# Deformable-convolution block: deeper gather and pair-sum rings, and the offset convolution spread over the taps in parts

A Trainium2 kernel in raw Bass, reviewed for correctness before it was run.

## The reference

~~~python
import numpy as np
import jax
import jax.numpy as jnp
def _softmax(x, axis=-1):
    return jax.nn.softmax(x, axis=axis)
def _gelu(x):
    return jax.nn.gelu(x, approximate=True)
def _silu(x):
    return jax.nn.silu(x)
def _sigmoid(x):
    return jax.nn.sigmoid(x)
def _layernorm(x, axis=-1, eps=1e-5):
    m = jnp.mean(x, axis=axis, keepdims=True)
    v = jnp.var(x, axis=axis, keepdims=True)
    return (x - m) / jnp.sqrt(v + eps)
def _scatter_add(tgt, idx, src, axis=0):
    return tgt.at[idx].add(src)
def _segment_sum(src, seg, n):
    return jax.ops.segment_sum(src, seg, n)
kernel_name = 'mk_conv_preact_d2_conv_nchw128_68fb1d'
def setup_inputs(seed: int = 0):
    np.random.seed(seed)
    _w = jnp.asarray
    def _rec_inputs():
        import jax
        import jax.numpy as jnp
        _gk = jax.random.key(seed)
        x = 7.22e-05 + 1 * jax.random.normal(jax.random.fold_in(_gk, 1), (4, 128, 128, 128), jnp.float32)
        return x
    x = _rec_inputs()
    def _L0_conv_setup():
        import jax, jax.numpy as jnp
        import numpy as np
        DIM, D_STATE, D_CONV, EXPAND = (128, 16, 4, 2)
        D_INNER = EXPAND * DIM
        DT_RANK = (DIM + 15) // 16
        def _mamba(xn, W_in, conv_w, conv_b, W_xproj, W_dt, b_dt, A_log, D, W_out):
            Bsz, L, _ = xn.shape
            d_inner, d_conv = conv_w.shape
            d_state = A_log.shape[1]
            dt_rank = W_dt.shape[1]
            xz = xn @ W_in.T
            xin, z = jnp.split(xz, 2, axis=-1)
            xc = jnp.swapaxes(xin, 1, 2)
            xc = jax.lax.conv_general_dilated(xc, conv_w[:, None, :], window_strides=(1,), padding=[(d_conv - 1, 0)], feature_group_count=d_inner)
            xc = xc + conv_b[None, :, None]
            u = jax.nn.silu(jnp.swapaxes(xc, 1, 2))
            x_dbl = u @ W_xproj.T
            dt, Bm, Cm = jnp.split(x_dbl, [dt_rank, dt_rank + d_state], axis=-1)
            delta = jax.nn.softplus(dt @ W_dt.T + b_dt)
            A = -jnp.exp(A_log)
            def step(h, xs):
                d_t, B_t, C_t, u_t = xs
                dA = jnp.exp(d_t[..., None] * A)
                h = dA * h + (d_t * u_t)[..., None] * B_t[:, None, :]
                y = jnp.einsum('bdn,bn->bd', h, C_t)
                return (h, y)
            xs = (jnp.swapaxes(delta, 0, 1), jnp.swapaxes(Bm, 0, 1), jnp.swapaxes(Cm, 0, 1), jnp.swapaxes(u, 0, 1))
            h0 = jnp.zeros((Bsz, d_inner, d_state), delta.dtype)
            _, ys = jax.lax.scan(step, h0, xs)
            y = jnp.swapaxes(ys, 0, 1) + u * D
            y = y * jax.nn.silu(z)
            return y @ W_out.T
        key = jax.random.key(seed)
        ks = jax.random.split(key, 8)
        B, H, W = (4, 128, 128)
        x = jax.random.normal(ks[0], (B, DIM, H, W), dtype=jnp.float32)
        W_in = jax.random.normal(ks[1], (2 * D_INNER, DIM)) / np.sqrt(DIM)
        conv_w = jax.random.normal(ks[2], (D_INNER, D_CONV)) / np.sqrt(D_CONV)
        conv_b = jnp.zeros((D_INNER,), jnp.float32)
        W_xproj = jax.random.normal(ks[3], (DT_RANK + 2 * D_STATE, D_INNER)) / np.sqrt(D_INNER)
        W_dt = jax.random.normal(ks[4], (D_INNER, DT_RANK)) / np.sqrt(DT_RANK)
        b_dt = jax.random.normal(ks[5], (D_INNER,)) * 0.1
        A_log = jnp.log(jnp.tile(jnp.arange(1, D_STATE + 1, dtype=jnp.float32), (D_INNER, 1)))
        Dskip = jnp.ones((D_INNER,), jnp.float32)
        W_out = jax.random.normal(ks[6], (DIM, D_INNER)) / np.sqrt(D_INNER)
        return {'x': x, 'ln_w': jnp.ones((DIM,), jnp.float32), 'ln_b': jnp.zeros((DIM,), jnp.float32), 'W_in': W_in, 'conv_w': conv_w, 'conv_b': conv_b, 'W_xproj': W_xproj, 'W_dt': W_dt, 'b_dt': b_dt, 'A_log': A_log, 'D': Dskip, 'W_out': W_out}
    _L0_conv_all = _L0_conv_setup()
    _L0_conv_in = {k: v for k, v in _L0_conv_all.items() if k in ('ln_w', 'ln_b', 'W_in', 'conv_w', 'conv_b', 'W_xproj', 'W_dt', 'b_dt', 'A_log', 'D', 'W_out', )}
    del _L0_conv_all
    def _L1_conv_setup():
        import jax, jax.numpy as jnp
        import numpy as np
        KH, KW = (3, 3)
        SH, SW = (1, 1)
        PH, PW = (1, 1)
        DH, DW = (1, 1)
        DG = 1
        def _conv(x, w):
            return jax.lax.conv_general_dilated(x, w, window_strides=(SH, SW), padding=((PH, PH), (PW, PW)), rhs_dilation=(DH, DW), dimension_numbers=('NCHW', 'OIHW', 'NCHW'))
        def _deform_im2col(data_im, offset, mask):
            B, C, H, W = data_im.shape
            K = KH * KW
            Ho, Wo = (offset.shape[2], offset.shape[3])
            Cg = C // DG
            off = offset.reshape(B, DG, K, 2, Ho, Wo)
            off_y, off_x = (off[:, :, :, 0], off[:, :, :, 1])
            msk = mask.reshape(B, DG, 1, K, Ho, Wo)
            gi = jnp.repeat(jnp.arange(KH), KW)
            gj = jnp.tile(jnp.arange(KW), KH)
            base_y = (jnp.arange(Ho) * SH - PH)[None, :] + (gi * DH)[:, None]
            base_x = (jnp.arange(Wo) * SW - PW)[None, :] + (gj * DW)[:, None]
            y = base_y[None, None, :, :, None].astype(off_y.dtype) + off_y
            x = base_x[None, None, :, None, :].astype(off_x.dtype) + off_x
            y0 = jnp.floor(y)
            x0 = jnp.floor(x)
            ly = y - y0
            lx = x - x0
            y0i = y0.astype(jnp.int32)
            x0i = x0.astype(jnp.int32)
            y1i = y0i + 1
            x1i = x0i + 1
            flat = data_im.reshape(B, DG, Cg, H * W)
            def gather(yi, xi):
                valid = (yi >= 0) & (yi < H) & (xi >= 0) & (xi < W)
                idx = jnp.clip(yi, 0, H - 1) * W + jnp.clip(xi, 0, W - 1)
                idxf = idx.reshape(B, DG, 1, -1)
                g = jnp.take_along_axis(flat, jnp.broadcast_to(idxf, (B, DG, Cg, idxf.shape[-1])), axis=-1)
                g = g.reshape(B, DG, Cg, K, Ho, Wo)
                return g * valid[:, :, None].astype(g.dtype)
            w00 = ((1 - ly) * (1 - lx))[:, :, None]
            w01 = ((1 - ly) * lx)[:, :, None]
            w10 = (ly * (1 - lx))[:, :, None]
            w11 = (ly * lx)[:, :, None]
            val = w00 * gather(y0i, x0i) + w01 * gather(y0i, x1i) + w10 * gather(y1i, x0i) + w11 * gather(y1i, x1i)
            val = val * msk
            return val.reshape(B, C * K, Ho, Wo)
        key = jax.random.key(seed)
        k1, k2, k3, k4 = jax.random.split(key, 4)
        B, C, H, W = (8, 128, 64, 64)
        Cout = 128
        data_im = jax.random.normal(k1, (B, C, H, W), dtype=jnp.float32)
        weight = jax.random.normal(k2, (Cout, C * KH * KW), dtype=jnp.float32) * (2.0 / (C * KH * KW)) ** 0.5
        offset_w = jax.random.normal(k3, (2 * DG * KH * KW, C, KH, KW), dtype=jnp.float32) * 0.1
        mask_w = jax.random.normal(k4, (DG * KH * KW, C, KH, KW), dtype=jnp.float32) * 0.1
        return {'data_im': data_im, 'weight': weight, 'offset_w': offset_w, 'mask_w': mask_w}
    _L1_conv_all = _L1_conv_setup()
    _L1_conv_in = {k: v for k, v in _L1_conv_all.items() if k in ('weight', 'offset_w', 'mask_w', )}
    del _L1_conv_all
    return {
        "x": x,
        "L0_conv_ln_w": _L0_conv_in["ln_w"],
        "L0_conv_ln_b": _L0_conv_in["ln_b"],
        "L0_conv_W_in": _L0_conv_in["W_in"],
        "L0_conv_conv_w": _L0_conv_in["conv_w"],
        "L0_conv_conv_b": _L0_conv_in["conv_b"],
        "L0_conv_W_xproj": _L0_conv_in["W_xproj"],
        "L0_conv_W_dt": _L0_conv_in["W_dt"],
        "L0_conv_b_dt": _L0_conv_in["b_dt"],
        "L0_conv_A_log": _L0_conv_in["A_log"],
        "L0_conv_D": _L0_conv_in["D"],
        "L0_conv_W_out": _L0_conv_in["W_out"],
        "L1_conv_weight": _L1_conv_in["weight"],
        "L1_conv_offset_w": _L1_conv_in["offset_w"],
        "L1_conv_mask_w": _L1_conv_in["mask_w"],
    }
def reference(x, L0_conv_ln_w, L0_conv_ln_b, L0_conv_W_in, L0_conv_conv_w, L0_conv_conv_b, L0_conv_W_xproj, L0_conv_W_dt, L0_conv_b_dt, L0_conv_A_log, L0_conv_D, L0_conv_W_out, L1_conv_weight, L1_conv_offset_w, L1_conv_mask_w):
    import jax
    import jax.numpy as jnp
    def _L0_conv_ref(x, ln_w, ln_b, W_in, conv_w, conv_b, W_xproj, W_dt, b_dt, A_log, D, W_out):
        import jax, jax.numpy as jnp
        import numpy as np
        DIM, D_STATE, D_CONV, EXPAND = (128, 16, 4, 2)
        D_INNER = EXPAND * DIM
        DT_RANK = (DIM + 15) // 16
        def _mamba(xn, W_in, conv_w, conv_b, W_xproj, W_dt, b_dt, A_log, D, W_out):
            Bsz, L, _ = xn.shape
            d_inner, d_conv = conv_w.shape
            d_state = A_log.shape[1]
            dt_rank = W_dt.shape[1]
            xz = xn @ W_in.T
            xin, z = jnp.split(xz, 2, axis=-1)
            xc = jnp.swapaxes(xin, 1, 2)
            xc = jax.lax.conv_general_dilated(xc, conv_w[:, None, :], window_strides=(1,), padding=[(d_conv - 1, 0)], feature_group_count=d_inner)
            xc = xc + conv_b[None, :, None]
            u = jax.nn.silu(jnp.swapaxes(xc, 1, 2))
            x_dbl = u @ W_xproj.T
            dt, Bm, Cm = jnp.split(x_dbl, [dt_rank, dt_rank + d_state], axis=-1)
            delta = jax.nn.softplus(dt @ W_dt.T + b_dt)
            A = -jnp.exp(A_log)
            def step(h, xs):
                d_t, B_t, C_t, u_t = xs
                dA = jnp.exp(d_t[..., None] * A)
                h = dA * h + (d_t * u_t)[..., None] * B_t[:, None, :]
                y = jnp.einsum('bdn,bn->bd', h, C_t)
                return (h, y)
            xs = (jnp.swapaxes(delta, 0, 1), jnp.swapaxes(Bm, 0, 1), jnp.swapaxes(Cm, 0, 1), jnp.swapaxes(u, 0, 1))
            h0 = jnp.zeros((Bsz, d_inner, d_state), delta.dtype)
            _, ys = jax.lax.scan(step, h0, xs)
            y = jnp.swapaxes(ys, 0, 1) + u * D
            y = y * jax.nn.silu(z)
            return y @ W_out.T
        Bsz, d_model = x.shape[:2]
        img_dims = x.shape[2:]
        L = int(np.prod(img_dims))
        xf = jnp.swapaxes(x.reshape(Bsz, d_model, L), 1, 2)
        mu = jnp.mean(xf, axis=-1, keepdims=True)
        var = jnp.mean(jnp.square(xf - mu), axis=-1, keepdims=True)
        xn = (xf - mu) * jax.lax.rsqrt(var + 1e-05) * ln_w + ln_b
        y = _mamba(xn, W_in, conv_w, conv_b, W_xproj, W_dt, b_dt, A_log, D, W_out)
        return jnp.swapaxes(y, 1, 2).reshape(x.shape)
    def _L1_conv_ref(data_im, weight, offset_w, mask_w):
        import jax, jax.numpy as jnp
        import numpy as np
        KH, KW = (3, 3)
        SH, SW = (1, 1)
        PH, PW = (1, 1)
        DH, DW = (1, 1)
        DG = 1
        def _conv(x, w):
            return jax.lax.conv_general_dilated(x, w, window_strides=(SH, SW), padding=((PH, PH), (PW, PW)), rhs_dilation=(DH, DW), dimension_numbers=('NCHW', 'OIHW', 'NCHW'))
        def _deform_im2col(data_im, offset, mask):
            B, C, H, W = data_im.shape
            K = KH * KW
            Ho, Wo = (offset.shape[2], offset.shape[3])
            Cg = C // DG
            off = offset.reshape(B, DG, K, 2, Ho, Wo)
            off_y, off_x = (off[:, :, :, 0], off[:, :, :, 1])
            msk = mask.reshape(B, DG, 1, K, Ho, Wo)
            gi = jnp.repeat(jnp.arange(KH), KW)
            gj = jnp.tile(jnp.arange(KW), KH)
            base_y = (jnp.arange(Ho) * SH - PH)[None, :] + (gi * DH)[:, None]
            base_x = (jnp.arange(Wo) * SW - PW)[None, :] + (gj * DW)[:, None]
            y = base_y[None, None, :, :, None].astype(off_y.dtype) + off_y
            x = base_x[None, None, :, None, :].astype(off_x.dtype) + off_x
            y0 = jnp.floor(y)
            x0 = jnp.floor(x)
            ly = y - y0
            lx = x - x0
            y0i = y0.astype(jnp.int32)
            x0i = x0.astype(jnp.int32)
            y1i = y0i + 1
            x1i = x0i + 1
            flat = data_im.reshape(B, DG, Cg, H * W)
            def gather(yi, xi):
                valid = (yi >= 0) & (yi < H) & (xi >= 0) & (xi < W)
                idx = jnp.clip(yi, 0, H - 1) * W + jnp.clip(xi, 0, W - 1)
                idxf = idx.reshape(B, DG, 1, -1)
                g = jnp.take_along_axis(flat, jnp.broadcast_to(idxf, (B, DG, Cg, idxf.shape[-1])), axis=-1)
                g = g.reshape(B, DG, Cg, K, Ho, Wo)
                return g * valid[:, :, None].astype(g.dtype)
            w00 = ((1 - ly) * (1 - lx))[:, :, None]
            w01 = ((1 - ly) * lx)[:, :, None]
            w10 = (ly * (1 - lx))[:, :, None]
            w11 = (ly * lx)[:, :, None]
            val = w00 * gather(y0i, x0i) + w01 * gather(y0i, x1i) + w10 * gather(y1i, x0i) + w11 * gather(y1i, x1i)
            val = val * msk
            return val.reshape(B, C * K, Ho, Wo)
        offset = _conv(data_im, offset_w)
        mask = jax.nn.sigmoid(_conv(data_im, mask_w))
        col = _deform_im2col(data_im, offset, mask)
        out = jnp.einsum('op,bphw->bohw', weight, col)
        return out
    def _gn(v, G=32, eps=1e-5):
        B_, C_, H_, W_ = v.shape
        g = v.reshape(B_, G, C_ // G, H_, W_)
        m = jnp.mean(g, axis=(2, 3, 4), keepdims=True)
        s = jnp.var(g, axis=(2, 3, 4), keepdims=True)
        return ((g - m) / jnp.sqrt(s + eps)).reshape(v.shape)
    def _ln_c(v, eps=1e-6):
        m = jnp.mean(v, axis=1, keepdims=True)
        s = jnp.var(v, axis=1, keepdims=True)
        return (v - m) / jnp.sqrt(s + eps)
    def _ln_t(v, eps=1e-5):
        m = jnp.mean(v, axis=-1, keepdims=True)
        s = jnp.var(v, axis=-1, keepdims=True)
        return (v - m) / jnp.sqrt(s + eps)
    def _to_tokens(v):
        B_, C_, H_, W_ = v.shape
        return v.reshape(B_, C_, H_ * W_).transpose(0, 2, 1)
    def _from_tokens(t, like):
        B_, C_, H_, W_ = like.shape
        return t.transpose(0, 2, 1).reshape(B_, C_, H_, W_)
    x = x + _L0_conv_ref(_gn(x), L0_conv_ln_w, L0_conv_ln_b, L0_conv_W_in, L0_conv_conv_w, L0_conv_conv_b, L0_conv_W_xproj, L0_conv_W_dt, L0_conv_b_dt, L0_conv_A_log, L0_conv_D, L0_conv_W_out)
    x = x + _L1_conv_ref(_gn(x), L1_conv_weight, L1_conv_offset_w, L1_conv_mask_w)
    return x
_drawn_inputs = setup_inputs
def setup_inputs(seed=0):
    import zlib
    import numpy as np
    out = dict(_drawn_inputs(seed))
    spreads = {'L0_conv_ln_w': (1.0, 0.2),
     'L0_conv_ln_b': (0.0, 0.1),
     'L0_conv_conv_b': (0.0, 0.1),
     'L0_conv_D': (1.0, 0.2)}
    factors = {}
    for name, (base, spread) in spreads.items():
        noise = np.random.default_rng([zlib.crc32(name.encode()), seed]).standard_normal(out[name].shape)
        drawn = base * np.exp(spread * noise) if base else spread * noise
        out[name] = jnp.asarray(drawn.astype(out[name].dtype))
    for name, factor in factors.items():
        out[name] = (out[name] * factor).astype(out[name].dtype)
    return out
~~~

## The kernel before

This version passed the check below.

Parts that the change does not touch are left out, as marked.

~~~python
from contextlib import ExitStack
import numpy as np
import concourse.bass as bass
from concourse import mybir
F32 = mybir.dt.float32
I32 = mybir.dt.int32
U32 = mybir.dt.uint32
ALU = mybir.AluOpType
ACT = mybir.ActivationFunctionType
P = 128
NB, C, H, W = 4, 128, 128, 128
L = H * W
DI, NH = 256, 2
NS, R = 16, 8
KC = 4
XR = R + 2 * NS
T = 512
NJ = L // T
ROWS = T // W
GN = 4
NG = NS // GN
EPS = 1e-5
KK = 9
NO = 3 * KK
TW = W + 3
LO, HI = -2.0, 128.0
def wait(eng, sem, value):
    if not isinstance(value, int) or value > 0:
        eng.wait_ge(sem, value)
def build(nc, A, out):
    x_img = A["x"].rearrange("b c h w -> b c (h w)")
    out_img = out.rearrange("b c h w -> b c (h w)")
    x1_dram = nc.dram_tensor("x1_dram", (NB, C, L), F32).ap()
    bc_dram = nc.dram_tensor("bc_dram", (NB, 2, NS, T), F32).ap()
    g_dram = nc.dram_tensor("g_dram", (NB, C, (H + 2) * W), F32).ap()
    table = nc.dram_tensor("table", (NB * TW * TW, 4 * C), F32).ap()
    with ExitStack() as keep:
        def kept(name, shape, dt=F32):
            return keep.enter_context(nc.sbuf_tensor(name, shape, dt))
        K = {
# ... lines 41 to 47 left out
        with ExitStack() as layer0:
            def held(name, shape, dt=F32):
                return layer0.enter_context(nc.sbuf_tensor(name, shape, dt))
            M = {
# ... lines 52 to 69 left out
class Names:
    def __init__(self, nc, ctx):
        self.nc, self.ctx = nc, ctx
    def sem(self, name):
        return self.ctx.enter_context(self.nc.semaphore(name))
    def sb(self, name, shape, dt=F32):
        return self.ctx.enter_context(self.nc.sbuf_tensor(name, shape, dt))
    def ps(self, name, shape):
        return self.ctx.enter_context(self.nc.psum_tensor(name, shape, F32))
# ... lines 79 to 93 left out
def gn1_block(nc, A, x_img, K, M):
    XT = 4 * T
    with ExitStack() as ctx:
# ... lines 97 to 127 left out
        NL = L // XT
# ... lines 129 to 194 left out
def mamba_block(nc, x_img, x1_dram, bc_dram, K, M):
    RA, RD, RH, RP = 2, 2, 4, 4
    FS = 11
    with ExitStack() as ctx:
# ... lines 199 to 249 left out
        def px(j):
            return slice(j * T, (j + 1) * T) if isinstance(j, int) else bass.ds(j * T, T)
        def later(j, b, k):
            return (j + (b + k) // NB, (b + k) % NB) if (b + k) // NB else (j, b + k)
        def schedule(eng, prologue, iteration):
# ... lines 255 to 259 left out
        def _(sp):
            def load_x(j, b):
                sp.dma_start(xt[:, b, :], x_img[b, :, px(j)]).then_inc(x_loaded[b], 16)
            def move_bc(j, b):
                U = j * NB + b
# ... lines 265 to 274 left out
            def after_tail(j, b, last):
                U = j * NB + b
                sp.wait_ge(x1_added, U + 3)
                sp.dma_start(x1_dram[b, :, px(j)], xt[:, b, :]).then_inc(x1_stored[b], 16)
                if not last:
                    sp.wait_ge(x1_counted, U + 1)
                    sp.wait_ge(x1_stored[b], j * 16 + 16)
# ... lines 282 to 286 left out
            def iteration(j, last):
                for b in range(NB):
                    if b > 0:
                        after_tail(j, b - 1, last)
                    if not (last and b == NB - 1):
                        move_bc(*later(j, b, 1))
                after_tail(j, NB - 1, last)
                if last:
# ... lines 295 to 298 left out
        def _(act):
            def part_a(j, b, stage):
                V = j * NB + b
# ... lines 302 to 370 left out
            B_AT = {7: (0,), 10: (1,), 11: (2,), 12: (3, 4)}
            A_AT = {13: (0,), 15: (1,)}
            LATE_AT = {0: (2, 3), 1: (4, 5)}
            def iteration(j, last):
                for b in range(NB):
                    for m in range(NS):
# ... lines 377 to 380 left out
                        step(j, b, m)
                        if not (last and b == NB - 1):
                            for stage in LATE_AT.get(m, ()):
                                part_a(*later(j, b, 1), stage)
                            for stage in B_AT.get(m, ()):
                                part_b(*later(j, b, 1), stage)
                        if not (last and b >= NB - 2):
                            for stage in A_AT.get(m, ()):
                                part_a(*later(j, b, 2), stage)
                for m in range(NS - 2, NS):
                    keep(j, NB - 1, m)
            schedule(act, prologue, iteration)
        @block.gpsimd
        def _(pool):
            def step(j, b, m):
                U = j * NB + b
# ... lines 397 to 410 left out
            def iteration(j, last):
                for b in range(NB):
                    for m in range(NS):
                        step(j, b, m)
                    if not (last and b == NB - 1):
                        delta_u(*later(j, b, 1))
            schedule(pool, prologue, iteration)
        @block.tensor
        def _(pe):
# ... lines 420 to 454 left out
            def tail(j, b, bank_free):
                U = j * NB + b
# ... lines 457 to 475 left out
            B_AT = {2: (7,), 6: (8,), 8: (9, 10)}
            A_AT = {9: (0,), 11: (1,), 13: (2,), 14: (3,), 15: (4, 5)}
            def iteration(j, last):
                for b in range(NB):
                    U = j * NB + b
                    if not (last and b == NB - 1):
                        stage(*later(j, b, 1), 6)
                    if b > 0:
                        tail(j, b - 1, (act_front, (U + 1) * FS + (0 if last and b == NB - 1 else 7)))
                    for m in range(NS):
                        step(j, b, m)
                        if not (last and b == NB - 1):
                            for k in B_AT.get(m, ()):
                                stage(*later(j, b, 1), k)
                        if not (last and b >= NB - 2):
                            for k in A_AT.get(m, ()):
                                stage(*later(j, b, 2), k)
                U = j * NB + NB - 1
                tail(j, NB - 1, (x1_added, U + 2) if last else (act_front, (U + 2) * FS + 7))
            schedule(pe, prologue, iteration)
        @block.vector
        def _(dve):
            def norm(j, b):
                V = j * NB + b
# ... lines 500 to 506 left out
            def scan(j, b, m):
                idx = (j * NB + b) * NS + m
                dve.wait_ge(dA_ready, idx + 1)
                dve.wait_ge(dbu_made, idx + NS + 1)
                dve.wait_ge(h_kept, idx + 1)
                for h in range(NH):
                    last = dve.tensor_tensor_scan(hs[:, m % RH, h, :], dA[:, m % RA, h, :], dbu[:, m % RD, h, :],
                                                  carry[:, b, m, h:h + 1], ALU.mult, ALU.add)
                last.then_inc(scanned, 1)
            def times_c(j, b, m):
                U = j * NB + b
                if m % GN == 0:
                    dve.wait_ge(c_landed[m // GN], U * 16 + 16)
                dve.wait_ge(scanned, U * NS + m + 3)
                dve.wait_ge(p_used, U * NS + m + 1)
                dve.tensor_tensor(pr[:, m % RP, :, :], hs[:, m % RH, :, :], Cb[:, m:m + 1, :].to_broadcast([P, NH, T]),
                                  ALU.mult).then_inc(p_made, 1)
            def gate(j, b):
                U = j * NB + b
                dve.wait_ge(p_used, (U + 1) * NS + RP)
                for h in range(NH):
                    last = dve.scalar_tensor_tensor(out=yg[:, h, :], in0=u[:, b % 2, h, :], scalar=M["vecs"][:, h, 2:3],
                                                    in1=y[:, h, :], op0=ALU.mult, op1=ALU.add)
                last.then_inc(skipped, 1)
                dve.wait_ge(skipped, U + 1)
                dve.tensor_tensor(yg[:, :, :], yg[:, :, :], sz[:, b, :, :], ALU.mult).then_inc(gated, 1)
            def add_x(j, b):
                U = j * NB + b
                dve.wait_ge(wo_out, U + 1)
                dve.tensor_tensor(xt[:, b, :], xt[:, b, :], front[:, 1, :], ALU.add).then_inc(x1_added, 1)
                dve.wait_ge(x1_added, U + 3)
                dve.sem_inc(dve_pause, 1)
                where = slice(j * 6, j * 6 + 6) if isinstance(j, int) else bass.ds(j * 6, 6)
                dve.bn_stats(K["stats2"][:, b, where], xt[:, b, :]).then_inc(x1_counted, 1)
            def prologue():
                dve.sem_inc(scanned, 2)
                dve.sem_inc(p_made, NS)
                dve.sem_inc(p_used, RP)
                dve.sem_inc(gated, 1)
                dve.sem_inc(x1_added, 2)
                dve.memset(carry[:, :, :, :], 0.0).then_inc(init_done, 1)
                dve.memset(xin[:, :, :, 0:KC - 1], 0.0).then_inc(init_done, 1)
                dve.wait_ge(init_done, 2)
                norm(0, 0)
                deltas(0, 0)
                norm(0, 1)
            def iteration(j, last):
                for b in range(NB):
                    for m in range(NS):
                        scan(j, b, m)
                        if m > 0:
                            times_c(j, b, m - 1)
                        if m == 1 and b > 0:
                            gate(j, b - 1)
                        if m == 3 and b > 0:
                            add_x(j, b - 1)
                        if m == 13 and not (last and b == NB - 1):
                            deltas(*later(j, b, 1))
                        if m == 14 and not (last and b >= NB - 2):
                            norm(*later(j, b, 2))
                    times_c(j, b, NS - 1)
                gate(j, NB - 1)
                add_x(j, NB - 1)
            schedule(dve, prologue, iteration)
def gn2_block(nc, K, g_dram, table):
    FZ = 2 * TW * 4 * C // P
    with ExitStack() as ctx:
        n = Names(nc, ctx)
        mv = n.sb("gn2_mv", [P, NB, 2])
        tmp = n.sb("gn2_tmp", [P, 3, NB])
        zeros = n.sb("zeros", [P, FZ])
        psum = n.ps("gn2_psum", [P, T])
        zero_ready, zeroed = n.sem("zero_ready"), n.sem("zeroed")
        mv_ready, spread_ready = n.sem("gn2_mv_ready"), n.sem("gn2_spread_ready")
        mean_out, var_out, root_ready = n.sem("gn2_mean_out"), n.sem("gn2_var_out"), n.sem("gn2_root")
        chain = n.sem("gn2_chain")
        block = ctx.enter_context(nc.Block())
        rows = table.rearrange("(b y x) c -> b y (x c)", b=NB, y=TW)
        @block.sync
        def _(sp):
            sp.wait_ge(zero_ready, 1)
            count = 0
            for b in range(NB):
                for y in (0, TW - 2):
                    flat = rows[b, y:y + 2, :].rearrange("y (q f) -> (y q) f", q=P // 2)
                    sp.dma_start(flat, zeros[:, :]).then_inc(zeroed, 16)
                    count += 16
                for y in (0, H + 1):
                    sp.dma_start(g_dram[b, :, y * W:(y + 1) * W], zeros[:, 0:W]).then_inc(zeroed, 16)
                    count += 16
            sp.wait_ge(zeroed, count)
            for b in range(NB):
                for x in (0, TW - 2):
                    sp.dma_start(rows[b, 1:P + 1, x * 4 * C:(x + 2) * 4 * C], zeros[:, 0:8 * C]).then_inc(zeroed, 16)
                    count += 16
            sp.wait_ge(zeroed, count)
        @block.scalar
        def _(act):
            act.wait_ge(var_out, 1)
            nc.scalar.activation(tmp[:, 2, :], psum[:, NB:2 * NB], ACT.Sqrt, bias=K["eps"][:, :]).then_inc(root_ready, 1)
        @block.tensor
        def _(pe):
            affine_pe(pe, K, mv, psum, mv_ready, spread_ready, mean_out, var_out)
        @block.vector
        def _(dve):
            count = [0]
            def link(ins):
                count[0] += 1
                ins.then_inc(chain, 1)
                dve.wait_ge(chain, count[0])
            dve.memset(zeros[:, :], 0.0).then_inc(zero_ready, 1)
            for b in range(NB):
                last = dve.bn_aggr(mv[:, b, :], K["stats2"][:, b, :])
            last.then_inc(mv_ready, 1)
            affine_dve(dve, link, mv, psum, tmp, K["affine2"], mv_ready, spread_ready, mean_out, root_ready)
def table_block(nc, K, x1_dram, g_dram, table):
    with ExitStack() as ctx:
        n = Names(nc, ctx)
        xa = n.sb("x1_in", [P, 2, T])
        ga = n.sb("g_chan", [P, 2, T])
        gt = n.sb("g_pix", [P, 2, ROWS, C])
        tp = n.ps("g_turned", [P, 2, ROWS, C])
        loaded = [n.sem(f"x1_loaded{s}") for s in range(2)]
        g_stored = [n.sem(f"g_stored{s}") for s in range(2)]
        t_stored = [n.sem(f"t_stored{s}") for s in range(2)]
        g_ready, turned, copied = n.sem("g_ready"), n.sem("turned"), n.sem("copied")
        block = ctx.enter_context(nc.Block())
        spots = table.rearrange("(b y x) c -> b x y c", b=NB, y=TW)
        def schedule(eng, iteration):
            iteration(0)
            with eng.Fori(1, NJ) as j:
                iteration(j)
        def span(start, size):
            return slice(start, start + size) if isinstance(start, int) else bass.ds(start, size)
        @block.sync
        def _(sp):
            def iteration(j):
                for b in range(NB):
                    V, s = j * NB + b, b % 2
                    wait(sp, g_ready, V - 1)
                    sp.dma_start(xa[:, s, :], x1_dram[b, :, span(j * T, T)]).then_inc(loaded[s], 16)
                    sp.wait_ge(g_ready, V + 1)
                    sp.dma_start(g_dram[b, :, span(j * T + W, T)], ga[:, s, :]).then_inc(g_stored[s], 16)
            schedule(sp, iteration)
            for s in range(2):
                sp.wait_ge(g_stored[s], 16 * NJ * NB // 2)
        @block.scalar
        def _(act):
            def iteration(j):
                for b in range(NB):
                    V, s = j * NB + b, b % 2
                    uses = j * 2 + b // 2
                    act.wait_ge(loaded[s], uses * 16 + 16)
                    wait(act, turned, V - 1)
                    wait(act, g_stored[s], uses * 16)
                    nc.scalar.activation(ga[:, s, :], xa[:, s, :], ACT.Identity, bias=K["affine2"][:, 1, b:b + 1],
                                         scale=K["affine2"][:, 0, b:b + 1]).then_inc(g_ready, 1)
            schedule(act, iteration)
        @block.tensor
        def _(pe):
            def iteration(j):
                for b in range(NB):
                    V, s = j * NB + b, b % 2
                    pe.wait_ge(g_ready, V + 1)
                    wait(pe, copied, V - 1)
                    for r in range(ROWS):
                        last = pe.transpose(tp[:, s, r, :], ga[:, s, r * W:(r + 1) * W], K["ident"][:, :])
                    last.then_inc(turned, 1)
            schedule(pe, iteration)
        @block.vector
        def _(dve):
            def iteration(j):
                for b in range(NB):
                    V, s = j * NB + b, b % 2
                    uses = j * 2 + b // 2
                    dve.wait_ge(turned, V + 1)
                    wait(dve, t_stored[s], uses * 64)
                    dve.tensor_copy(gt[:, s, :, :], tp[:, s, :, :]).then_inc(copied, 1)
            schedule(dve, iteration)
        @block.gpsimd
        def _(pool):
            def iteration(j):
                for b in range(NB):
                    V, s = j * NB + b, b % 2
                    pool.wait_ge(copied, V + 1)
                    pool.sem_inc(pool_spare, 1)
                    for q in range(4):
                        dst = spots[b, 2 - q % 2:2 - q % 2 + W, span(j * ROWS + 2 - q // 2, ROWS), q * C:(q + 1) * C]
                        pool.dma_start(dst, gt[:, s, :, :]).then_inc(t_stored[s], 16)
            pool_spare = n.ctx.enter_context(nc.semaphore("pool_spare"))
            schedule(pool, iteration)
            for s in range(2):
                pool.wait_ge(t_stored[s], 64 * NJ * NB // 2)
def deform_block(nc, A, K, x1_dram, g_dram, table, out_img):
    RG, RS, RV, RT = 4, 2, 2, 2
    with ExitStack() as ctx:
        n = Names(nc, ctx)
        gs = n.sb("g_slab", [P, 2, ROWS + 2, W + 2])
        w_off = n.sb("w_off", [P, KK, NO])
        w_tap = n.sb("w_tap", [P, KK, C])
        base = n.sb("base", [P, ROWS, 2 * KK])
        pos = n.sb("pos", [P, ROWS, 2 * KK])
        cell_i = n.sb("cell_i", [P, ROWS, 2 * KK], I32)
        cell = n.sb("cell", [P, ROWS, 2 * KK])
        over = n.sb("over", [P, ROWS, 2 * KK])
        frac = n.sb("frac", [P, ROWS, 2 * KK])
        rest = n.sb("rest", [P, ROWS, 2 * KK])
        mask = n.sb("mask", [P, ROWS, KK])
        wy = n.sb("wy", [P, 2, ROWS, KK])
        flat = n.sb("flat", [P, ROWS, KK])
        index = n.sb("index", [P, 2, KK, ROWS], U32)
        wts = n.sb("wts", [P, 2, KK, ROWS, 4])
        G = n.sb("gathered", [P, RG, ROWS, 4 * C])
        S = n.sb("pair_sums", [P, RS, ROWS, 2 * C])
        vt = n.sb("sampled", [P, RT, T])
        xr = n.sb("residual", [P, 2, T])
        oc = n.ps("offsets", [P, T])
        vp = n.ps("sampled_psum", [P, RV, T])
        acc = n.ps("conv_out", [P, 2, T])
        weights = n.sem("w1_loaded")
        slab = [n.sem(f"slab_loaded{s}") for s in range(2)]
        x_in = [n.sem(f"residual_loaded{s}") for s in range(2)]
        o_out = [n.sem(f"out_stored{s}") for s in range(2)]
        edges = n.sem("edges_zero")
        off_out, mask_ready, pos_ready = n.sem("off_out"), n.sem("mask_ready"), n.sem("pos_ready")
        index_ready, chain = n.sem("index_ready"), n.sem("coord_chain")
        got = [n.sem(f"gathered{s}") for s in range(RG)]
        weighted, added = n.sem("weighted"), n.sem("added")
        turned, copied, conved = n.sem("sample_turned"), n.sem("sample_copied"), n.sem("tap_done")
        finished = n.sem("finished")
        sp_pause = n.sem("sp_pause1")
        block = ctx.enter_context(nc.Block())
        LINKS = 14
        def span(start, size):
            return slice(start, start + size) if isinstance(start, int) else bass.ds(start, size)
        def later(j, b, k):
            return (j + (b + k) // NB, (b + k) % NB) if (b + k) // NB else (j, b + k)
        def before(j, b):
            return (j, b - 1) if b else (j - 1, NB - 1)
        def schedule(eng, prologue, iteration, epilogue):
            prologue()
            iteration(0, True, False)
            with eng.Fori(1, NJ - 1) as j:
                iteration(j, False, False)
            iteration(NJ - 1, False, True)
            epilogue()
        @block.sync
        def _(sp):
            def load_slab(j, b):
                s = b % 2
                sp.dma_start(gs[:, s, :, 1:W + 1], g_dram[b, :, span(j * T, (ROWS + 2) * W)]
                             .rearrange("c (y x) -> c y x", x=W)).then_inc(slab[s], 16)
            def load_x(j, b):
                sp.dma_start(xr[:, b % 2, :], x1_dram[b, :, span(j * T, T)]).then_inc(x_in[b % 2], 16)
            def store(j, b):
                V, s = j * NB + b, b % 2
                sp.wait_ge(finished, V + 1)
                sp.sem_inc(sp_pause, 1)
                sp.dma_start(out_img[b, :, span(j * T, T)], xr[:, s, :]).then_inc(o_out[s], 16)
                sp.wait_ge(o_out[s], (j * 2 + b // 2) * 16 + 16)
            def prologue():
                sp.dma_start(w_off[:, :, :], A["w_off"]).then_inc(weights, 16)
                sp.dma_start(w_tap[:, :, :], A["w_tap"]).then_inc(weights, 16)
                sp.dma_start(base[:, :, :], A["base"]).then_inc(weights, 16)
                sp.wait_ge(edges, 1)
                for b in range(2):
                    load_slab(0, b)
                    load_x(0, b)
            def iteration(j, first, last):
                for b in range(NB):
                    if not (first and b == 0):
                        store(*before(j, b))
                        if not (last and b == NB - 1):
                            load_x(*later(j, b, 1))
                    if not (last and b >= NB - 2):
                        sp.wait_ge(off_out, j * NB + b + 1)
                        sp.sem_inc(sp_pause, 1)
                        load_slab(*later(j, b, 2))
            def epilogue():
                store(NJ - 1, NB - 1)
            schedule(sp, prologue, iteration, epilogue)
        @block.gpsimd
        def _(pool):
            def iteration(j, first, last):
                for b in range(NB):
                    for k in range(KK):
                        tap = j * (NB * KK) + b * KK + k
                        slot = (b * KK + k) % RG
                        if k == 0:
                            pool.wait_ge(index_ready, j * NB + b + 1)
                        pool.wait_ge(added, tap + 1)
                        pool.sem_inc(pool_spare, 1)
                        for r in range(ROWS):
                            pool.indirect_dma_start(G[:, slot, r, :], None, table,
                                                    bass.IndirectOffsetOnAxis(index[:, b % 2, k, r:r + 1], 0))\
                                .then_inc(got[slot], 16)
            pool_spare = n.ctx.enter_context(nc.semaphore("pool_spare2"))
            schedule(pool, lambda: None, iteration, lambda: None)
        @block.scalar
        def _(act):
            def masks(j, b):
                V = j * NB + b
                act.wait_ge(off_out, V + 1)
                wait(act, pos_ready, V)
                nc.scalar.activation(mask[:, :, :], oc[:, 0:ROWS * NO].rearrange("p (r o) -> p r o", o=NO)[:, :, 2 * KK:NO],
                                     ACT.Sigmoid).then_inc(mask_ready, 1)
            def prologue():
                masks(0, 0)
            def iteration(j, first, last):
                for b in range(NB):
                    for k in range(KK):
                        tap = j * (NB * KK) + b * KK + k
                        slot = (b * KK + k) % RT
                        act.wait_ge(turned, tap + 1)
                        wait(act, conved, tap - 1)
                        nc.scalar.activation(vt[:, slot, :], vp[:, slot, :], ACT.Copy).then_inc(copied, 1)
                        if k == 3 and not (last and b == NB - 1):
                            masks(*later(j, b, 1))
            schedule(act, prologue, iteration, lambda: None)
        @block.tensor
        def _(pe):
            def offsets(j, b):
                V, s = j * NB + b, b % 2
                pe.wait_ge(slab[s], (j * 2 + b // 2) * 16 + 16)
                wait(pe, pos_ready, V)
                for r in range(ROWS):
                    for k in range(KK):
                        last = pe.matmul(oc[:, r * NO:(r + 1) * NO], gs[:, s, r + k // 3, k % 3:k % 3 + W],
                                         w_off[:, k, :], start=k == 0, stop=k == KK - 1)
                last.then_inc(off_out, 1)
            def turn(j, b, k):
                tap = j * (NB * KK) + b * KK + k
                pe.wait_ge(added, tap + RG + 1)
                wait(pe, copied, tap - 1)
                for r in range(ROWS):
                    for q in range(2):
                        last = pe.matmul(vp[:, (b * KK + k) % RV, r * W:(r + 1) * W],
                                         S[:, (b * KK + k) % RS, r, q * C:(q + 1) * C], K["ident"][:, :],
                                         start=q == 0, stop=q == 1)
                last.then_inc(turned, 1)
            def conv(j, b, k):
                tap = j * (NB * KK) + b * KK + k
                pe.wait_ge(copied, tap + 1)
                if k == 0:
                    wait(pe, finished, j * NB + b - 1)
                pe.matmul(acc[:, b % 2, :], w_tap[:, k, :], vt[:, (b * KK + k) % RT, :],
                          start=k == 0, stop=k == KK - 1).then_inc(conved, 1)
            def prologue():
                pe.wait_ge(weights, 48)
                pe.wait_ge(edges, 1)
                offsets(0, 0)
            def iteration(j, first, last):
                for b in range(NB):
                    for k in range(KK):
                        turn(j, b, k)
                        if k > 0:
                            conv(j, b, k - 1)
                        if k == 1 and not (last and b == NB - 1):
                            offsets(*later(j, b, 1))
                    conv(j, b, KK - 1)
            schedule(pe, prologue, iteration, lambda: None)
        @block.vector
        def _(dve):
            def positions(j, b):
                V, s = j * NB + b, b % 2
                at = [0]
                def link(ins):
                    at[0] += 1
                    ins.then_inc(chain, 1)
                    dve.wait_ge(chain, V * LINKS + (at[0] + 1))
                dve.wait_ge(mask_ready, V + 1)
                raw = oc[:, 0:ROWS * NO].rearrange("p (r o) -> p r o", o=NO)[:, :, 0:2 * KK]
                link(dve.tensor_tensor(pos[:, :, :], raw, base[:, :, :], ALU.add))
                link(dve.tensor_scalar(pos[:, :, :], pos[:, :, :], LO, HI, ALU.max, ALU.min))
                link(dve.tensor_copy(cell_i[:, :, :], pos[:, :, :]))
                link(dve.tensor_copy(cell[:, :, :], cell_i[:, :, :]))
                link(dve.tensor_tensor(over[:, :, :], cell[:, :, :], pos[:, :, :], ALU.is_gt))
                link(dve.tensor_tensor(cell[:, :, :], cell[:, :, :], over[:, :, :], ALU.subtract))
                link(dve.tensor_tensor(frac[:, :, :], pos[:, :, :], cell[:, :, :], ALU.subtract))
                link(dve.scalar_tensor_tensor(out=flat[:, :, :], in0=cell[:, :, 0:KK], scalar=float(TW),
                                              in1=cell[:, :, KK:2 * KK], op0=ALU.mult, op1=ALU.add))
                link(dve.tensor_scalar(index[:, s, :, :].rearrange("p k r -> p r k"), flat[:, :, :],
                                       float(b * TW * TW + 2 * TW + 2), None, ALU.add))
                link(dve.tensor_scalar(rest[:, :, :], frac[:, :, :], -1.0, 1.0, ALU.mult, ALU.add))
                link(dve.tensor_tensor(wy[:, 0, :, :], rest[:, :, 0:KK], mask[:, :, :], ALU.mult))
                link(dve.tensor_tensor(wy[:, 1, :, :], frac[:, :, 0:KK], mask[:, :, :], ALU.mult))
                dve.sem_inc(pos_ready, 1)
                for q in range(4):
                    side = (rest, frac)[q % 2][:, :, KK:2 * KK]
                    last = dve.tensor_tensor(wts[:, s, :, :, q].rearrange("p k r -> p r k"), wy[:, q // 2, :, :], side,
                                             ALU.mult)
                link(last)
                if b == NB - 1:
                    link(dve.tensor_scalar(base[:, :, 0:KK], base[:, :, 0:KK], float(ROWS), None, ALU.add))
                else:
                    dve.sem_inc(chain, 1)
                dve.sem_inc(index_ready, 1)
                assert at[0] <= LINKS
            def weigh(j, b, k):
                tap = j * (NB * KK) + b * KK + k
                slot = (b * KK + k) % RG
                dve.wait_ge(got[slot], (j * 9 + (b * KK + k) // RG) * 64 + 64)
                g = G[:, slot, :, :].rearrange("p r (q c) -> p (r q) c", q=4)
                w = wts[:, b % 2, k, :, :].rearrange("p r q -> p (r q)").unsqueeze(2).to_broadcast([P, 4 * ROWS, C])
                dve.tensor_tensor(g, g, w, ALU.mult).then_inc(weighted, 1)
            def pair(j, b, k):
                tap = j * (NB * KK) + b * KK + k
                dve.wait_ge(weighted, tap + 1)
                wait(dve, turned, tap - 1)
                g = G[:, (b * KK + k) % RG, :, :]
                dve.tensor_tensor(S[:, (b * KK + k) % RS, :, :], g[:, :, 0:2 * C], g[:, :, 2 * C:4 * C], ALU.add)\
                    .then_inc(added, 1)
            def finish(j, b):
                V, s = j * NB + b, b % 2
                dve.wait_ge(conved, (V + 1) * KK)
                dve.wait_ge(x_in[s], (j * 2 + b // 2) * 16 + 16)
                dve.tensor_tensor(xr[:, s, :], xr[:, s, :], acc[:, s, :], ALU.add).then_inc(finished, 1)
            def prologue():
                dve.sem_inc(added, RG)
                dve.sem_inc(chain, 1)
                dve.memset(gs[:, :, :, 0:W + 2:W + 1], 0.0).then_inc(edges, 1)
                dve.wait_ge(weights, 48)
                positions(0, 0)
            def iteration(j, first, last):
                for b in range(NB):
                    for k in range(KK):
                        weigh(j, b, k)
                        if k > 0:
                            pair(j, b, k - 1)
                        if k == 2 and not (first and b == 0):
                            finish(*before(j, b))
                        if k == 4 and not (last and b == NB - 1):
                            positions(*later(j, b, 1))
                    pair(j, b, KK - 1)
            def epilogue():
                finish(NJ - 1, NB - 1)
            schedule(dve, prologue, iteration, epilogue)
def kernel(**inputs):
    import concourse.bacc as _bacc
    from concourse.bass_utils import run_bass_kernel_spmd as _run
    f = {k: np.asarray(v) for k, v in inputs.items()}
    nc = _bacc.Bacc("TRN2", target_bir_lowering=False, num_devices=1)
    eye = np.eye(P, dtype=np.float32)
    row = np.arange(ROWS)[:, None] - 1 + np.arange(KK)[None, :] // 3
    col = np.arange(W)[:, None] - 1 + np.arange(KK)[None, :] % 3
    base = np.zeros((W, ROWS, 2 * KK), np.float32)
    base[:, :, 0:KK] = row[None]
    base[:, :, KK:] = col[:, None, :]
    off = f["L1_conv_offset_w"].transpose(1, 2, 3, 0).reshape(C, KK, 2 * KK)
    msk = f["L1_conv_mask_w"].transpose(1, 2, 3, 0).reshape(C, KK, KK)
    arrays = {
        "x": f["x"],
        "ident": eye,
        "center": eye - np.float32(1 / C),
        "mean_all": np.full((P, P), 1 / C, np.float32),
        "group_mean": np.kron(np.eye(32, dtype=np.float32), np.full((4, 4), 0.25, np.float32)),
        "base": base,
        "ln_w": f["L0_conv_ln_w"], "ln_b": f["L0_conv_ln_b"],
        "w_in": f["L0_conv_W_in"].T, "conv_w": f["L0_conv_conv_w"], "conv_b": f["L0_conv_conv_b"],
        "w_x": f["L0_conv_W_xproj"].T, "w_dt": f["L0_conv_W_dt"].T, "b_dt": f["L0_conv_b_dt"],
        "a_log": f["L0_conv_A_log"], "skip": f["L0_conv_D"], "w_out": f["L0_conv_W_out"].T,
        "w_off": np.concatenate([off[:, :, 0::2], off[:, :, 1::2], msk], axis=2),
        "w_tap": f["L1_conv_weight"].reshape(C, C, KK).transpose(1, 2, 0),
    }
    arrays = {k: np.ascontiguousarray(v) for k, v in arrays.items()}
    aps = {k: nc.dram_tensor(f"in_{k}", v.shape, F32, kind="ExternalInput").ap() for k, v in arrays.items()}
    out = nc.dram_tensor("out", (NB, C, H, W), F32, kind="ExternalOutput").ap()
    build(nc, aps, out)
    r = _run(nc, [{f"in_{k}": v for k, v in arrays.items()}], core_ids=[0])
    return r.results[0]["out"]
~~~

## The change

The change deepens the ring of gathered samples from four slots to six and the ring of pair sums from two to four, so that gathers and the vector engine can run further ahead of the tensor engine. It also cuts the 36 offset and mask matmuls of the next image into parts of eight. One part is issued after each of the first five taps, so they no longer form one long burst between two taps. The sigmoid and the coordinate arithmetic move to later taps to match, and the waits that depend on ring depth are rewritten in terms of `RG` and `RS`.

~~~diff
--- before.py
+++ after.py
@@ -697,9 +697,9 @@
             schedule(pool, iteration)
             for s in range(2):
                 pool.wait_ge(t_stored[s], 64 * NJ * NB // 2)
 def deform_block(nc, A, K, x1_dram, g_dram, table, out_img):
-    RG, RS, RV, RT = 4, 2, 2, 2
+    RG, RS, RV, RT = 6, 4, 2, 2
     with ExitStack() as ctx:
         n = Names(nc, ctx)
         gs = n.sb("g_slab", [P, 2, ROWS + 2, W + 2])
         w_off = n.sb("w_off", [P, KK, NO])
@@ -736,8 +736,10 @@
         finished = n.sem("finished")
         sp_pause = n.sem("sp_pause1")
         block = ctx.enter_context(nc.Block())
         LINKS = 14
+        OFF = 8
+        PARTS = -(-ROWS * KK // OFF)
         def span(start, size):
             return slice(start, start + size) if isinstance(start, int) else bass.ds(start, size)
         def later(j, b, k):
             return (j + (b + k) // NB, (b + k) % NB) if (b + k) // NB else (j, b + k)
@@ -819,22 +821,24 @@
                         slot = (b * KK + k) % RT
                         act.wait_ge(turned, tap + 1)
                         wait(act, conved, tap - 1)
                         nc.scalar.activation(vt[:, slot, :], vp[:, slot, :], ACT.Copy).then_inc(copied, 1)
-                        if k == 3 and not (last and b == NB - 1):
+                        if k == PARTS and not (last and b == NB - 1):
                             masks(*later(j, b, 1))
             schedule(act, prologue, iteration, lambda: None)
         @block.tensor
         def _(pe):
-            def offsets(j, b):
+            def offsets(j, b, part):
                 V, s = j * NB + b, b % 2
-                pe.wait_ge(slab[s], (j * 2 + b // 2) * 16 + 16)
-                wait(pe, pos_ready, V)
-                for r in range(ROWS):
-                    for k in range(KK):
-                        last = pe.matmul(oc[:, r * NO:(r + 1) * NO], gs[:, s, r + k // 3, k % 3:k % 3 + W],
-                                         w_off[:, k, :], start=k == 0, stop=k == KK - 1)
-                last.then_inc(off_out, 1)
+                if part == 0:
+                    pe.wait_ge(slab[s], (j * 2 + b // 2) * 16 + 16)
+                    wait(pe, pos_ready, V)
+                for i in range(OFF * part, min(OFF * (part + 1), ROWS * KK)):
+                    r, k = divmod(i, KK)
+                    last = pe.matmul(oc[:, r * NO:(r + 1) * NO], gs[:, s, r + k // 3, k % 3:k % 3 + W],
+                                     w_off[:, k, :], start=k == 0, stop=k == KK - 1)
+                if part == PARTS - 1:
+                    last.then_inc(off_out, 1)
             def turn(j, b, k):
                 tap = j * (NB * KK) + b * KK + k
                 pe.wait_ge(added, tap + RG + 1)
                 wait(pe, copied, tap - 1)
@@ -853,17 +857,18 @@
                           start=k == 0, stop=k == KK - 1).then_inc(conved, 1)
             def prologue():
                 pe.wait_ge(weights, 48)
                 pe.wait_ge(edges, 1)
-                offsets(0, 0)
+                for part in range(PARTS):
+                    offsets(0, 0, part)
             def iteration(j, first, last):
                 for b in range(NB):
                     for k in range(KK):
                         turn(j, b, k)
                         if k > 0:
                             conv(j, b, k - 1)
-                        if k == 1 and not (last and b == NB - 1):
-                            offsets(*later(j, b, 1))
+                        if k < PARTS and not (last and b == NB - 1):
+                            offsets(*later(j, b, 1), k)
                     conv(j, b, KK - 1)
             schedule(pe, prologue, iteration, lambda: None)
         @block.vector
         def _(dve):
@@ -904,16 +909,16 @@
                 assert at[0] <= LINKS
             def weigh(j, b, k):
                 tap = j * (NB * KK) + b * KK + k
                 slot = (b * KK + k) % RG
-                dve.wait_ge(got[slot], (j * 9 + (b * KK + k) // RG) * 64 + 64)
+                dve.wait_ge(got[slot], (j * (NB * KK // RG) + (b * KK + k) // RG) * 64 + 64)
                 g = G[:, slot, :, :].rearrange("p r (q c) -> p (r q) c", q=4)
                 w = wts[:, b % 2, k, :, :].rearrange("p r q -> p (r q)").unsqueeze(2).to_broadcast([P, 4 * ROWS, C])
                 dve.tensor_tensor(g, g, w, ALU.mult).then_inc(weighted, 1)
             def pair(j, b, k):
                 tap = j * (NB * KK) + b * KK + k
                 dve.wait_ge(weighted, tap + 1)
-                wait(dve, turned, tap - 1)
+                wait(dve, turned, tap + 1 - RS)
                 g = G[:, (b * KK + k) % RG, :, :]
                 dve.tensor_tensor(S[:, (b * KK + k) % RS, :, :], g[:, :, 0:2 * C], g[:, :, 2 * C:4 * C], ALU.add)\
                     .then_inc(added, 1)
             def finish(j, b):
@@ -934,9 +939,9 @@
                         if k > 0:
                             pair(j, b, k - 1)
                         if k == 2 and not (first and b == 0):
                             finish(*before(j, b))
-                        if k == 4 and not (last and b == NB - 1):
+                        if k == PARTS + 1 and not (last and b == NB - 1):
                             positions(*later(j, b, 1))
                     pair(j, b, KK - 1)
             def epilogue():
                 finish(NJ - 1, NB - 1)
~~~

## The check

The check is the build for the chip, then a run in the instruction-level simulator with its race detector on. The run must end, and the outputs must be finite and agree with the reference within bounds. The ways it can end:

A. it passes
B. a data race: two accesses to the same memory (SBUF, PSUM or DRAM) that nothing orders, a PSUM bank conflict among them
C. a semaphore race: a wait that different increments can meet, or an increment or clear that is not ordered with a wait and can change what the wait sees
D. deadlock or hang: instructions wait on each other for ever, whether the build finds the cycle, the simulator stops, or the run times out
E. NaN or inf turns up in an output or on the way
F. wrong values: finite, but they differ from the reference by more than the check allows
G. a read of memory that was never written or still holds another tile's data, or an access out of bounds
H. the build refuses the kernel: no space, an operand or instruction that the hardware rules do not allow, or a check of the builder such as low-precision accumulation
I. the chip stops the program with an error

## The review, before the run

Constants: `ROWS * KK` is 36 and `OFF` is 8, so `PARTS` is 5 and the parts hold 8, 8, 8, 8 and 4 matmuls. `NB * KK` is 36, which 6 and 4 both divide. Slots `(b * KK + k) % RG` and `% RS` therefore carry on unbroken from one trip of `j` to the next.

**Gather ring G.** `added` starts at `RG` = 6, and the pool waits for `tap + 1`. Taps 0 to 5 pass at once, and tap 6 needs 7, which is `pair(0)`. Each refill thus follows the last reader of its slot. A slot receives 4 DMAs of 16 per use and 6 uses per `j`. `(j * (NB * KK // RG) + (b * KK + k) // RG) * 64 + 64` gives 64 to 384 at j = 0 and starts at 448 at j = 1, as it should. The increments of a slot's next use cannot mix with the present wait, since that use is issued only after `pair` of the present one.

**Pair-sum ring S.** `pair(tap)` overwrites the slot of tap-4. `wait(dve, turned, tap + 1 - RS)` asks for tap-3 completions, so `turn(tap-4)` is done. `turn` waits for `tap + RG + 1`, which matches the new start value. Relaxing this wait removes no other ordering: `finish` waits on `conved` itself, and `positions` waits on `mask_ready`.

**Bank oc.** One accumulation group is open at a time, because `divmod(i, KK)` keeps the old order. Groups now stay open across `turn` and `conv`, but those write `vp` and `acc`, which are other banks. By the PSUM page of the Trainium skill, a starting matmul clears written-bits only in its own bank, so the partial sums in oc survive. Part 0 waits `pos_ready` >= V, meaning the previous `positions` has read oc, and that itself followed the sigmoid through `mask_ready`. Parts 1 to 4 follow part 0 on the same engine. `off_out` rises once per image, on the last matmul of part 4 (i = 32 to 35, not empty).

**Slab.** `load_slab` for V+2 waits `off_out` >= V+1, so all five parts of V have read the slot. Part 0 now runs at k = 0 rather than k = 1. Its slab was requested one image earlier, after a `finish` that the vector engine has already passed, so there is no cycle.

**Order of waits at the moved stages.** This deserves the least trust.
- The vector engine at k = 6 issues `weigh(6)` and `pair(5)`, then waits for the mask.
- `pair(5)` lets PE run `turn(5)`. PE issued part 4 at k = 4, before it.
- ACT copies tap 5, which needs `conved` up to tap 3. PE issued `conv(3)` at k = 4.
- ACT then runs `masks` at k = 5, `off_out` already being due, and the vector engine goes on.

PE needs `pair(6)` only afterwards. The old k = 3 and k = 4 placement had the same shape, so no cycle appears. The last image skips offsets, masks and positions under the same condition in all three engines. The prologue runs all five parts before `masks(0, 0)`.

**index and wts.** `positions` at (b, k = 6) writes the half last used by image b-1. All nine gathers of that image were waited for by `weigh`, and `pair` waited on `weighted` for each `weigh` of that image, which reads wts. The pool still waits `index_ready` at k = 0. Six taps of lookahead can cross into the next image, but only after that wait.

**mask.** `wait(act, pos_ready, V)` keeps the single buffer safe.

**Wait helper.** `tap + 1 - RS` is an int at j = 0 and is skipped while not positive. In the loop j >= 1 makes it at least 33.

**Space.** G grows from 32 to 48 KiB per partition and S from 8 to 16 KiB. With about 24 KiB of other tiles in this block and small kept constants, this is far below the roughly 208 KiB usable (SBUF page of the Trainium skill). PSUM stays at five banks. Two more semaphores are taken.

**Numerics.** The order of every accumulation is unchanged, and every oc column is written before it is read.

**Remaining risk.** Up to 24 indirect DMAs may now be outstanding on the pool queue instead of 16. At 128 rows each, that is modest for the descriptor rings.

Chances: A 92, B 2, C 1, D 2, E 0.5, F 1, G 0.5, H 1, I 0.

Forecast: A

## The result

The version passed the check.

## Which parts matter

Each of these was run through the same check:

- the change without its part at lines 908 to 908 (from `dve.wait_ge(got[slot], (j * 9 + (b * KK + k) // RG) * 64 + 64)`) of the kernel before: deadlocked ("DeadlockException: Deadlock detected! / simulate(): machine quiescent with 7 timeline(s) still parked — deadlock: /   core 0 I-10840: parked on DeviceAcquire { device: Engine { engine: DVE, component: WAIT_STAGE }, role: OTHER, parts: DeviceParts { mask: 65535, mode: 0 } }")
- the change without its part at lines 915 to 938 (from `wait(dve, turned, tap - 1)`) of the kernel before: deadlocked ("DeadlockException: Deadlock detected! / simulate(): machine quiescent with 17 timeline(s) still parked — deadlock: /   core 0 I-5306: parked on SemWait { wait: SyncWait { sync_type: semaphore, id: 197, ant_name: Some("finished"), wait_mode: sem_ge_imm, wait_value: Some(1), wait_reg: None }, receive_overhead_ns: 0 }")

## Why

Two runs with a part left out bear on two of the places where the ring depth and the tap numbers matter. The rest is read from the code.

**The count on `got`.** With `RG` = 6 a slot is filled 6 times per `j`, since `NB * KK // RG` is 36 // 6. The line `(j * (NB * KK // RG) + (b * KK + k) // RG) * 64 + 64` asks for 448 at the first tap of j = 1, which is the seventh fill of slot 0 at 4 DMAs of 16.

The run that kept `j * 9` deadlocked. Counted out, the wait at that tap (tap 36) becomes 640, ten fills. At that point `added` is 6 + 36 = 42, so the pool can issue taps up to 41 and slot 0 stands at 448 at most. In code order the vector engine stops in `weigh` of tap 36, before `pair` of tap 36. The pool stops before tap 42, which needs `added` at 43, the increment of that same `pair`. Each waits for the other. At j = 0 the old factor is multiplied by zero, so the first trip hides it. The printed message names only an instruction parked on acquiring the vector engine's wait stage; the semaphore follows from the arithmetic.

**The tap of `positions`.** The run that kept both old lines at 915 to 938 deadlocked. It put back `wait(dve, turned, tap - 1)` and the call at k = 4.
- In image 0 the vector engine at k = 4 has issued `pair` up to tap 3, then stops in `positions` on `mask_ready`.
- The scalar engine reaches `masks` only after its copy at k = 5, and it also needs `off_out`.
- The tensor engine issues part 4, which raises `off_out`, after `turn` of tap 4. That `turn` needs `pair` of tap 4, which the vector engine issues at k = 5, after the `positions` it is stuck in.

The message agrees: a wait for `finished` >= 1 was parked, and the first `finish` comes in image 1.

The other half of that run, the old `turned` wait, is only stricter than the new one and is the shape that passed with two slots, so it should not be the cause. It was not run alone.

In the version that passes, `positions` sits at k = 6, after `pair(5)`. That lets `turn(5)` run, the scalar copy of tap 5 follows, and then `masks`. Part 4 and `conv(3)` were already issued at k = 4. By the same trace k = 5 would also lock, because `pair(5)` would still be behind; not run.

**The ring S.** `wait(dve, turned, tap + 1 - RS)` asks that tap-3 turns be complete, so `turn` of tap-4, the last reader of the slot, is done. One less would let `pair` overwrite a slot that the tensor engine may be reading; not run.

**The ring G.** `dve.sem_inc(added, RG)` and the pool's `tap + 1` make a refill wait for the `pair` that read the slot six taps before. Since 36 divides by 6 and by 4, slots carry on across `j`. A depth such as 5 would restart at slot 0 out of step; not run.

**The bank `oc`.** The 36 matmuls keep their order through `divmod(i, KK)`, and `turn` and `conv` between the parts write `vp` and `acc`, other banks. A group cut between two parts therefore keeps its partial sum. Only `part == PARTS - 1` raises `off_out`, so the sigmoid and the next slab load wait for all five parts.

The evidence does not settle whether any of the remaining pieces is needed on its own, nor whether the deeper rings make the kernel faster.

## On a chip

The Trainium skill, in its page on debugging hangs, warns that too many descriptors for the SBUF carveout on the Pool queue can hang a kernel. The code now allows 24 indirect DMAs of 128 rows to be outstanding there instead of 16. Nothing shown says how close that comes to the ring's capacity.

## The review in hindsight

The forecast was right. The step that decided it was the trace of waits at the moved stages: "`pair(5)` lets PE run `turn(5)`. PE issued part 4 at k = 4, before it." The second run with a part left out deadlocked at this place, which the review had named as the one deserving the least trust. The count "64 to 384 at j = 0 and starts at 448 at j = 1" was the other point that mattered, and the first run shows that keeping the old factor of 9 locks the kernel.

One gap remains. The review showed that k = 6 works but did not say that it is the earliest tap that can, given `masks` at k = 5. It also called the outstanding DMAs "modest for the descriptor rings" without a count against any capacity.

## What to carry to other kernels

When a ring's depth changes, recompute every wait that holds uses per outer trip as a literal, and evaluate it at the second trip, since the first multiplies the error by zero. When a producer stage is moved later in a software pipeline, see whether its consumers must move too. Then check, in each engine's code order, that nothing the producer needs sits behind the consumer's wait.
